# A change to a kernel

A Trainium2 kernel in Tile for eight cores. Each change is traced through the code before it is run; then its result is given, and at the end why.

## The inputs

From the reference program:

~~~python
kernel_name = 'mk_adj_preln_d4_adj_r2_f86ce2'
~~~

The reference program's inputs, by name, type and shape, before any split over the cores:

~~~text
x: bfloat16 [64, 128, 256]
adj: bfloat16 [64, 128, 128]
nodemask: bfloat16 [64, 128]
L0_gnn_Wqk: bfloat16 [256, 512]
L0_gnn_Wv: bfloat16 [256, 256]
L1_gnn_Wq_w: bfloat16 [256, 256]
L1_gnn_Wq_b: bfloat16 [256]
L1_gnn_Wk_w: bfloat16 [256, 256]
L1_gnn_Wk_b: bfloat16 [256]
L1_gnn_Wv_w: bfloat16 [256, 256]
L1_gnn_Wv_b: bfloat16 [256]
L2_gnn_w: bfloat16 [256, 256]
L2_gnn_a: bfloat16 [256]
L3_gnn_W1: bfloat16 [512, 256]
L3_gnn_b1: bfloat16 [512]
L3_gnn_gamma: bfloat16 [512]
L3_gnn_beta: bfloat16 [512]
L3_gnn_W2: bfloat16 [256, 512]
L3_gnn_b2: bfloat16 [256]
~~~

## The kernel

This version passes the check below. Parts that the changes do not touch are left out, as marked.

~~~python
import concourse.bass as bass
from concourse import mybir
from concourse.libnrt import CoreAddress, get_dma_mask_from_physical, logical_to_physical_core_id
ALL8 = ("core_a", "core_b", "hbm")
BF16 = mybir.dt.bfloat16
F32 = mybir.dt.float32
A = mybir.AluOpType
AF = mybir.ActivationFunctionType
EPS = 1e-5
G = 2
NG = 8 // G
D = 256
W = G * 128
SKEW = 4000
def input_shard_spec():
    return {"x": (ALL8, None, None), "adj": (ALL8, None, None), "nodemask": (ALL8, None)}
def flat(t):
    return t[:].rearrange("p a b -> p (a b)")
class Bank:
    def __init__(self, shape, dt):
        self.shape, self.dt = shape, dt
        self.left, self.end, self.slot, self.tile = 0, 0.0, None, None
    def __getitem__(self, idx):
        return self.tile[idx]
class Op:
    def __init__(self, idx, alts, group):
        self.idx, self.alts, self.group = idx, alts, group
        self.preds, self.succs, self.banks = set(), [], []
        self.prio = self.ready = 0.0
        self.eng = self.start = self.end = None
class Plan:
    TAIL = {"T": 200.0, "V": 170.0, "S": 190.0, "P": 130.0}
    SAME = {"T": 0.0, "V": 130.0, "S": 150.0, "P": 60.0}
    def __init__(self):
        self.ops, self.writer, self.readers, self.arrive, self.group = [], {}, {}, {}, 0
    def load(self, key, t):
        self.arrive[key] = t
    def add(self, alts, r=(), w=()):
        op = Op(len(self.ops), alts, self.group)
        for k in r:
            b = k[0] if isinstance(k, tuple) else k
            if k in self.writer:
                op.preds.add(self.writer[k])
            elif k in self.arrive:
                op.ready = max(op.ready, self.arrive[k])
            else:
                raise KeyError(k)
            if isinstance(b, Bank) and b not in op.banks:
                op.banks.append(b)
        for k in w:
            b = k[0] if isinstance(k, tuple) else k
            if isinstance(b, Bank) and b not in op.banks:
                op.banks.append(b)
            if k in self.writer:
                op.preds.add(self.writer[k])
            self.writer[k] = op
        op.preds.discard(op)
        for b in op.banks:
            b.left += 1
        for p in op.preds:
            p.succs.append(op)
        self.ops.append(op)
        return op
    @staticmethod
    def cost(eng, c, t):
        return c * (0.84 if t < 12000 else 0.53) if eng == "T" else c
    def order(self, skew):
        for op in reversed(self.ops):
            c = min(self.cost(e, a[0], 1e9) + self.TAIL[e] for e, a in op.alts.items())
            op.prio = c + max((s.prio for s in op.succs), default=0.0)
        free = {"T": 1000.0, "V": 500.0, "S": 1800.0, "P": 1400.0}
        slots = [0.0] * 8
        held = [False] * 8
        waiting = {op: len(op.preds) for op in self.ops}
        avail = [op for op in self.ops if not op.preds]
        done = []
        def ready_on(op, e):
            t = op.ready
            for p in op.preds:
                t = max(t, p.end + (self.SAME[e] if p.eng == e else self.TAIL[p.eng]))
            return t
        while avail:
            best = {}
            nslot = min((slots[k] for k in range(8) if not held[k]), default=None)
            for op in avail:
                new = [b for b in op.banks if b.slot is None]
                if new and nslot is None:
                    continue
                pick = None
                for e, a in op.alts.items():
                    t = max(free[e], ready_on(op, e), (nslot + 150.0) if new else 0.0)
                    f = t + self.cost(e, a[0], t) * LOAD[e] + self.TAIL[e]
                    if pick is None or f < pick[0]:
                        pick = (f, t, e)
                f, t, e = pick
                rank = op.prio - skew * op.group
                best.setdefault(e, []).append((t, -rank, op.idx, op))
            choice = None
            for e, cands in best.items():
                t0 = min(c[0] for c in cands)
                c = min((c for c in cands if c[0] <= t0 + LOOK), key=lambda c: (c[1], c[2]))
                if choice is None or c[0] < choice[0]:
                    choice = (c[0], e, c[3])
            assert choice is not None, "no PSUM bank can be freed"
            t, e, op = choice
            for b in op.banks:
                if b.slot is None:
                    k = min((k for k in range(8) if not held[k]), key=lambda k: slots[k])
                    b.slot, held[k] = k, True
            op.eng, op.start = e, t
            op.end = free[e] = t + self.cost(e, op.alts[e][0], t)
            for b in op.banks:
                b.left -= 1
                b.end = max(b.end, op.end + self.TAIL[e])
                if b.left == 0:
                    held[b.slot], slots[b.slot] = False, b.end
            avail.remove(op)
            done.append(op)
            for s in op.succs:
                waiting[s] -= 1
                if waiting[s] == 0:
                    avail.append(s)
        assert len(done) == len(self.ops)
        return sorted(done, key=lambda o: (o.start, o.idx))
LOAD = {"T": 1.0, "V": 2.5, "S": 1.8, "P": 1.0}
LOOK = 60.0
def kernel(tc, ins, outs):
    nc = tc.nc
    out = outs[0]
    V, S, P, T = nc.vector, nc.scalar, nc.gpsimd, nc.tensor
    POOL, SP = mybir.EngineType.Pool, mybir.EngineType.SP
    with (
        tc.tile_pool(name="const", bufs=1) as cp,
        tc.tile_pool(name="work", bufs=1) as wp,
        tc.tile_pool(name="psum", bufs=1, space=bass.MemoryType.PSUM) as pp,
    ):
        S.preload_act_table_set("exp_and_others")
        plan = Plan()
        def bank(dt=F32, n=512):
            return Bank([128, n], dt)
        def ctile(shape, name, dt=BF16):
            return cp.tile(shape, dt, name=name)
        def wtile(g, shape, name, dt=BF16):
            return wp.tile(shape, dt, name=f"{name}_{g}")
        def v_ps(n, ptr=0):
            return 65 + 1.042 * n + 60 * ptr
        def v_ps16(n):
            return 65 + 0.521 * n
        def v_fast(n, ptr=0):
            return 67 + 0.27 * n + 60 * ptr
        def v_tt(n):
            return 67 + 0.53 * n
        def a_ps(n, extra=0):
            return 52 + 0.835 * n + 93 * extra
        def a_sb(n, extra=0):
            return 94 + 0.835 * n + 93 * extra
        def p_z(n):
            return 315 + 0.83 * n
        def p_tt(n):
            return 145 + 1.87 * n
        VT = 70
        PT = 148
        xs, adjs = [], []
        for g in range(NG):
            xs.append(wtile(g, [128, G, D], "x0"))
            adjs.append(wtile(g, [128, G, 128], "adj"))
        clock = [1470.0]
        def arrived(key, nbytes):
            clock[0] += max(nbytes / 360.0, 50.0) + 15
            plan.load(key, clock[0] + 920)
        def load_group(g):
            nc.sync.dma_start(xs[g][:], ins["x"][g * G : (g + 1) * G].rearrange("g n d -> n g d"))
            arrived(("x0", g), G * 65536)
            nc.sync.dma_start(adjs[g][:], ins["adj"][g * G : (g + 1) * G].rearrange("g n m -> n g m"))
            arrived(("adj", g), G * 65536)
        def load_w(name, rows, cols):
            t = ctile([128, rows // 128, cols], "w_" + name)
            nc.sync.dma_start(t[:], ins[name][:, :].rearrange("(c p) n -> p c n", p=128))
            arrived(name, rows * cols * 2)
            return t
# ... lines 181 to 183 left out
        def load_row(name, n):
            t = rowbuf[:, used[0] : used[0] + n]
            nc.sync.dma_start(rowbuf[0:1, used[0] : used[0] + n], ins[name][:].rearrange("(o n) -> o n", o=1))
            used[0] += n
            arrived(name, 110000)
            return t
# ... lines 190 to 194 left out
        masks = ctile([G, NG, 128], "masks")
# ... lines 196 to 214 left out
        b2r = load_row("L3_gnn_b2", 256)
        def mm(cols, calls, r, w):
            plan.add({"T": (cols, calls)}, r, w)
        def dve(cost, fn, r, w):
            plan.add({"V": (cost, fn)}, r, w)
        def act(cost, fn, r, w):
            plan.add({"S": (cost, fn)}, r, w)
        def pool(cost, fn, r, w):
            plan.add({"P": (cost, fn)}, r, w)
        def evac(dst, src, n, r, w, relu=False, bf=False):
            if relu:
                fv = lambda: V.tensor_scalar(dst(), src(), 0.0, None, A.max)
            else:
                fv = lambda: V.tensor_copy(dst(), src())
            fs = lambda: S.activation(dst(), src(), AF.Relu if relu else AF.Copy)
            plan.add({"V": (v_ps16(n) if bf else v_ps(n), fv), "S": (a_ps(n), fs)}, r, w)
        def tr(dst, src):
            T.matmul(dst, src, ident[: src.shape[0], : src.shape[0]], is_transpose=True)
        ident = ctile([128, 128], "ident")
        def mk_ident():
            P.memset(ident[:], 1.0)
            P.affine_select(
                out=ident[:], in_=ident[:], compare_op=A.is_equal, fill=0.0, base=0,
                pattern=[[-1, 128]], channel_multiplier=1,
            )
        ones = ctile([128, 256], "ones")
# ... lines 241 to 244 left out
        mhot = ctile([128, NG, G, 128], "mhot")
        pool(800, lambda: P.memset(mhot[:], 0.0), [], ["mhot0"])
        def rep(src, n, rkey, name):
            t = ctile([128, n, 128], name)
            def f(e):
                def go():
                    for k in range(n):
                        e.tensor_copy(t[:, k, :], src[:, k : k + 1].to_broadcast([128, 128]))
                return go
            plan.add({"P": (240 * n, f(P)), "V": (200 * n, f(V))}, [rkey], [name])
            return t
        warm = bank()
        dummy = ctile([128, 512], "dummy")
        pool(300, lambda: P.memset(dummy[:], 0.0), [], ["dummy"])
        def f():
            for _ in range(6):
                T.matmul(warm[:], dummy[:, 0:128], dummy[:], start=True, stop=True)
        mm(6 * 512, f, ["dummy"], [warm])
        def prep_l0():
            wqkT = ctile([128, 4, 256], "wqkT")
            pt = bank(BF16, 1024)
            for h in range(2):
                def f(h=h):
                    for a in (2 * h, 2 * h + 1):
                        for d in range(2):
                            tr(pt[:, a * 256 + d * 128 : a * 256 + (d + 1) * 128], wqk[:, d, a * 128 : (a + 1) * 128])
# ... lines 271 to 274 left out
                )
            m0 = ctile([128, 2, 256], "m0")
            pm = bank()
            def f():
                for d in range(2):
                    for a in range(2):
                        T.matmul(pm[:, d * 256 : (d + 1) * 256], wqkT[:, a, d * 128 : (d + 1) * 128], wqkT[:, 2 + a, :], start=a == 0, stop=a == 1)
            mm(1024, f, [("wqkT", 0), ("wqkT", 1)], [pm])
            evac(lambda: flat(m0), lambda: pm[:], 512, [pm], ["m0"])
            m16 = ctile([G, NG, 128], "m16", F32)
            dve(335, lambda: V.tensor_scalar(m16[:], masks[:], 1.0 / 16.0, None, A.mult), ["masks"], ["m16"])
            pmk = bank(BF16, 1024)
            mm(30, lambda: tr(pmk[:, 0:8], mask8[:]), ["mask8", "ident"], [pmk])
            def f():
                for k in range(G):
                    V.tensor_copy(mhot[:, :, k, k], pmk[:, 0:8].rearrange("p (g k) -> p g k", k=G)[:, :, k])
            dve(140, f, [pmk, "mhot0"], ["mhot"])
            return dict(m0=m0, m16=m16)
        def prep_l1():
            m1 = ctile([128, 2, 256], "m1")
            pm = bank()
            def f():
                for d in range(2):
                    for o in range(2):
                        T.matmul(pm[:, d * 256 : (d + 1) * 256], wq1[:, o, d * 128 : (d + 1) * 128], wk1[:, o, :], start=o == 0, stop=o == 1)
            mm(1024, f, ["L1_gnn_Wq_w", "L1_gnn_Wk_w"], [pm])
            evac(lambda: flat(m1), lambda: pm[:], 512, [pm], ["m1"])
            wv1T = ctile([128, 2, 256], "wv1T")
            pt = bank(BF16, 1024)
            def f():
                for d in range(2):
                    for o in range(2):
                        tr(pt[:, d * 256 + o * 128 : d * 256 + (o + 1) * 128], wv1[:, o, d * 128 : (d + 1) * 128])
            mm(512, f, ["L1_gnn_Wv_w", "ident"], [pt])
            evac(lambda: flat(wv1T), lambda: pt[:, 0:512], 512, [pt], ["wv1T"], bf=True)
            pb = bank()
            def f():
                for o in range(2):
                    T.matmul(pb[:, o : o + 1], bqr[:, o * 128 : (o + 1) * 128], ones[:, 0:1], start=True, stop=True)
                    T.matmul(pb[:, 2 + o : 3 + o], bkr[:, o * 128 : (o + 1) * 128], ones[:, 0:1], start=True, stop=True)
            mm(160, f, ["L1_gnn_Wq_b", "L1_gnn_Wk_b", "ones"], [(pb, "col")])
            bcol = ctile([128, 4], "bcol")
            dve(VT, lambda: V.tensor_copy(bcol[:], pb[:, 0:4]), [(pb, "col")], ["bcol"])
            bqrep = rep(bcol, 2, "bcol", "bqrep")
            def f():
                for o in range(2):
                    T.matmul(pb[:, 256:512], bqrep[:, o, :], wk1[:, o, :], start=o == 0, stop=o == 1)
                for d in range(2):
                    for o in range(2):
                        T.matmul(pb[:, 8 + d : 9 + d], wq1[:, o, d * 128 : (d + 1) * 128], bcol[:, 2 + o : 3 + o], start=o == 0, stop=o == 1)
            mm(700, f, ["bcol", "bqrep", "L1_gnn_Wq_w", "L1_gnn_Wk_w"], [(pb, "cu")])
            def f():
                for o in range(2):
                    T.matmul(pb[:, 10:11], bqrep[:, o, :], bcol[:, 2 + o : 3 + o], start=o == 0, stop=o == 1)
            mm(80, f, ["bcol", "bqrep"], [(pb, "s")])
            crow = ctile([128, 256], "crow")
            dve(331, lambda: V.tensor_scalar(crow[:], pb[:, 256:512], 1.0 / 128.0, None, A.mult), [(pb, "cu")], ["crow"])
            ucol = ctile([128, 3], "ucol", F32)
            dve(VT, lambda: V.tensor_copy(ucol[:], pb[:, 8:11]), [(pb, "cu"), (pb, "s")], ["ucol"])
            pv = bank()
            mm(256, lambda: T.matmul(pv[:, 0:256], ones[:, 0:128], bvr, start=True, stop=True), ["ones", "L1_gnn_Wv_b"], [pv])
            bvb = ctile([128, 256], "bvb")
            evac(lambda: bvb[:], lambda: pv[:, 0:256], 256, [pv], ["bvb"])
            return dict(m1=m1, wv1T=wv1T, bvb=bvb, crow=crow, urep=rep(ucol, 2, "ucol", "urep"), scol=ucol[:, 2:3])
        def prep_l2():
            pa = bank()
            mm(256, lambda: T.matmul(pa[:, 0:256], ones[:, 0:128], ar, start=True, stop=True), ["ones", "L2_gnn_a"], [pa])
            wa = ctile([128, 2], "wa", F32)
            junk = ctile([128, 256], "junk_wa")
            for d in range(2):
                dve(
                    350,
                    lambda d=d: V.tensor_tensor_reduce(junk[:], w2[:, d, :], pa[:, 0:256], 1.0, 0.0, A.mult, A.add, wa[:, d : d + 1]),
                    [pa, "L2_gnn_w"], ["wa"],
                )
            return dict(warep=rep(wa, 2, "wa", "warep"))
        def prep_l3():
# ... lines 352 to 354 left out
                def f(d=d):
                    for h in range(4):
                        tr(pt[:, d * 512 + h * 128 : d * 512 + (h + 1) * 128], w31[:, h, d * 128 : (d + 1) * 128])
                mm(512, f, ["L3_gnn_W1", "ident"], [(pt, d)])
                evac(lambda d=d: w1T[:, d, :], lambda d=d: pt[:, d * 512 : (d + 1) * 512], 512, [(pt, d)], [("w1T", d)], bf=True)
            gsum = ctile([128, 2], "gsum", F32)
            bsum = ctile([128, 2], "bsum", F32)
            wg = ctile([128, 2, 512], "wg")
            wgc = ctile([128, 2, 512], "wgc")
            junk = ctile([128, 512], "junk_wg")
            pga, pbe = bank(), bank()
            mm(512, lambda: T.matmul(pga[:], ones[:, 0:128], gar, start=True, stop=True), ["ones", "L3_gnn_gamma"], [pga])
            mm(512, lambda: T.matmul(pbe[:], ones[:, 0:128], ber, start=True, stop=True), ["ones", "L3_gnn_beta"], [pbe])
            for o in range(2):
                dve(
                    610,
                    lambda o=o: V.tensor_tensor_reduce(wg[:, o, :], w32[:, o, :], pga[:], 1.0, 0.0, A.mult, A.add, gsum[:, o : o + 1]),
                    [pga, "L3_gnn_W2"], [("gsum", o)],
                )
                dve(VT, lambda o=o: V.tensor_scalar(gsum[:, o : o + 1], gsum[:, o : o + 1], 1.0 / 512.0, None, A.mult), [("gsum", o)], [("gmean", o)])
                dve(
                    263, lambda o=o: V.tensor_scalar(wgc[:, o, :], wg[:, o, :], gsum[:, o : o + 1], None, A.subtract),
                    [("gmean", o)], [("wgc", o)],
                )
            w2T = ctile([128, 4, 256], "w2T")
            pt2 = bank(BF16, 1024)
            for k in range(2):
                def f(k=k):
                    for h in (2 * k, 2 * k + 1):
                        for o in range(2):
                            tr(pt2[:, h * 256 + o * 128 : h * 256 + (o + 1) * 128], wgc[:, o, h * 128 : (h + 1) * 128])
                mm(512, f, [("wgc", 0), ("wgc", 1), "ident"], [(pt2, k)])
                evac(
                    lambda k=k: w2T[:, 2 * k : 2 * k + 2, :].rearrange("p a d -> p (a d)"),
# ... lines 389 to 398 left out
            def f():
                for o in range(2):
                    T.matmul(pbt[:, o * 128 : (o + 1) * 128], brep[:, o, :], ident[:], start=True, stop=True)
# ... lines 402 to 404 left out
            return dict(w1T=w1T, w2T=w2T, betaB=betaB)
        def normalize(g, L, x, xk, var, nmean, rk):
            rs = wtile(g, [128, G], f"rstd{L}", F32)
            nm = wtile(g, [128, G], f"nm{L}", F32)
# ... lines 409 to 411 left out
                {"P": (PT, lambda: P.tensor_tensor(nm[:], nmean[:], rs[:], A.mult)),
                 "V": (VT, lambda: V.tensor_tensor(nm[:], nmean[:], rs[:], A.mult))},
                [("rs", L, g)], [("nm", L, g)],
            )
            for i in range(G):
                a = lambda i=i: (z[:, i], x[:, i], rs[:, i : i + 1], nm[:, i : i + 1])
                def fp(a=a):
                    o, x_, r_, n_ = a()
                    P.tensor_scalar(o, x_, r_, n_, A.mult, A.add)
                def fv(a=a):
                    o, x_, r_, n_ = a()
                    V.tensor_scalar(o, x_, r_, n_, A.mult, A.add)
                def fs(a=a):
                    o, x_, r_, n_ = a()
                    S.activation(o, x_, AF.Identity, scale=r_, bias=n_)
                plan.add(
                    {"P": (p_z(D), fp), "V": (v_fast(D, 2), fv), "S": (a_sb(D, 2), fs)},
                    [xk(i), ("rs", L, g), ("nm", L, g)], [("z", L, g, i)],
                )
            return z
        def layernorm_first(g):
            x = xs[g]
            st = wtile(g, [128, G, 6], "bnst", F32)
            mv = wtile(g, [128, G, 2], "mv", F32)
            for i in range(G):
                dve(335, lambda i=i: V.bn_stats(st[:, i], x[:, i]), [("x0", g)], [("st", g, i)])
                dve(75, lambda i=i: V.bn_aggr(mv[:, i], st[:, i]), [("st", g, i)], [("mv", g, i)])
            nmean = wtile(g, [128, G], "nmean0", F32)
            var = wtile(g, [128, G], "var0", F32)
            dve(
                2 * VT,
                lambda: (V.tensor_scalar(var[:], mv[:, :, 1], EPS, None, A.add), V.tensor_scalar(nmean[:], mv[:, :, 0], -1.0, None, A.mult)),
                [("mv", g, i) for i in range(G)], [("var", 0, g)],
            )
            return normalize(g, 0, x, lambda i: ("x0", g), var, nmean, ("var", 0, g))
        def layernorm(g, L, x, s1, s2):
            nmean = wtile(g, [128, G], f"nmean{L}", F32)
            q = wtile(g, [128, G], f"q{L}", F32)
            var = wtile(g, [128, G], f"var{L}", F32)
            ks1 = [("x", L, g, i) for i in range(G)]
            dve(VT, lambda: V.tensor_scalar(nmean[:], s1[:], -1.0 / D, None, A.mult), ks1, [("nmean", L, g)])
            dve(VT, lambda: V.scalar_tensor_tensor(q[:], s1[:], 1.0 / D, nmean[:], A.mult, A.mult), [("nmean", L, g)], [("q", L, g)])
            dve(
                VT, lambda: V.scalar_tensor_tensor(var[:], q[:], EPS, s2[:], A.add, A.add),
                [("q", L, g)] + [("s2", L, g, i) for i in range(G)], [("var", L, g)],
            )
            return normalize(g, L, x, lambda i: ("x", L, g, i), var, nmean, ("var", L, g))
        def residual(g, L, src, scale, x, xk, r):
            xn = wtile(g, [128, G, D], f"x{L}")
            s1 = wtile(g, [128, G], f"s1_{L}", F32)
            s2 = wtile(g, [128, G], f"s2_{L}", F32)
            jk = wtile(g, [128, D], "sqjunk")
# ... lines 464 to 471 left out
                def fs(i=i):
                    S.activation(jk[:], xn[:, i], AF.Square, scale=1.0 / 16.0, accum_out=s2[:, i : i + 1])
                def fv(i=i):
                    V.tensor_tensor_reduce(jk[:], xn[:, i], xn[:, i], 1.0 / 256.0, 0.0, A.mult, A.add, s2[:, i : i + 1])
                plan.add({"S": (a_sb(D, 1), fs), "V": (345, fv)}, [("x", L, g, i)], [("s2", L, g, i)])
            return xn, s1, s2
        def transposed_relu(g, L, z):
            pt = bank(BF16, 1024)
            for i in range(G):
                def f(i=i):
                    for c in range(2):
                        tr(pt[:, c * W + i * 128 : c * W + (i + 1) * 128], z[:, i, c * 128 : (c + 1) * 128])
                mm(256, f, [("z", L, g, i), "ident"], [(pt, i)])
            hT = wtile(g, [128, 2, W], f"hT{L}")
            evac(lambda: flat(hT), lambda: pt[:, 0 : 2 * W], 2 * W, [(pt, i) for i in range(G)], [("hT", L, g)], relu=True, bf=True)
            return hT
# ... lines 488 to 490 left out
                def f(e=e):
                    o = pg[:, e * W : (e + 1) * W]
                    if bias_row is not None:
                        T.matmul(o, bias_row[:, e * 128 : (e + 1) * 128], ones[:, 0:W], start=True, stop=False)
                    for d in range(2):
                        T.matmul(o, m[:, d, e * 128 : (e + 1) * 128], hT[:, d, :], start=bias_row is None and d == 0, stop=d == 1)
# ... lines 497 to 500 left out
        def values(g, L, hT, w, wk, bias_row=None, bk=()):
            pv = bank()
            for i in range(G):
                def f(i=i):
                    o = pv[:, i * D : (i + 1) * D]
                    if bias_row is not None:
                        T.matmul(o, ones[:, 0:128], bias_row, start=True, stop=False)
                    for d in range(2):
                        T.matmul(o, hT[:, d, i * 128 : (i + 1) * 128], w[:, d, :], start=bias_row is None and d == 0, stop=d == 1)
                mm(2 * D + (D if bias_row is not None else 0), f, [("hT", L, g), wk, *bk], [(pv, i)])
            return pv
        def values_sb(g, L, *args):
            pv = values(g, L, *args)
            vs = wtile(g, [128, G, D], f"vs{L}")
            evac(lambda: flat(vs), lambda: pv[:], G * D, [(pv, i) for i in range(G)], [("vs", L, g)])
            return vs
        def graph_structure(g):
            a = adjs[g]
            pt = bank(BF16, 1024)
            def f():
                for i in range(G):
                    tr(pt[:, i * 128 : (i + 1) * 128], a[:, i, :])
            mm(W, f, [("adj", g), "ident"], [pt])
            aT = wtile(g, [128, G, 128], "aT")
            H = wtile(g, [128, G, 128], "H")
            HT = wtile(g, [128, G, 128], "HT")
            evac(lambda: flat(aT), lambda: pt[:, 0:W], W, [pt], [("aT", g)], bf=True)
            dve(135, lambda: V.tensor_scalar(H[:], a[:], 0.0, None, A.not_equal), [("adj", g)], [("H", g)])
            dve(135, lambda: V.tensor_scalar(HT[:], aT[:], 0.0, None, A.not_equal), [("aT", g)], [("HT", g)])
            pd = bank()
            def f():
                for i in range(G):
                    T.matmul(pd[:, i : i + 1], HT[:, i, :], aT[:, i, 0:1], start=True, stop=True)
                    T.matmul(pd[:, G + i : G + i + 1], H[:, i, :], ones[:, 0:1], start=True, stop=True)
                    T.matmul(pd[:, 2 * G + i : 2 * G + i + 1], aT[:, i, :], ones[:, 0:1], start=True, stop=True)
            mm(6 * 50, f, [("H", g), ("HT", g), ("aT", g), "ones"], [(pd, "d")])
            dd = wtile(g, [128, 3 * G], "dd", F32)
            dm = wtile(g, [128, 2 * G], "dm", F32)
            dn = wtile(g, [128, 2 * G], "dn", F32)
            dve(VT, lambda: V.tensor_copy(dd[:], pd[:, 0 : 3 * G]), [(pd, "d")], [("dd", g)])
            dve(VT, lambda: V.tensor_scalar(dm[:], dd[:, 0 : 2 * G], 1.2e-38, None, A.max), [("dd", g)], [("dm", g)])
            dve(94, lambda: V.reciprocal(dm[:], dm[:]), [("dm", g)], [("dr", g)])
            dve(VT, lambda: V.scalar_tensor_tensor(dn[:], dd[:, 0 : 2 * G], 0.0, dm[:], A.is_gt, A.mult), [("dr", g)], [("dn", g)])
            dg = wtile(g, [128, G, 128], "dg")
            BDHT = wtile(g, [128, G, 128], "BDHT")
# ... lines 546 to 548 left out
                    {"P": (340, lambda i=i: P.tensor_scalar(dg[:, i], ident[:], dn[:, i : i + 1], 1.0, A.mult, A.mult)),
                     "V": (163, lambda i=i: V.tensor_scalar(dg[:, i], ident[:], dn[:, i : i + 1], None, A.mult))},
# ... lines 551 to 554 left out
                def fs(c=c):
                    o, s_, p_ = c()
                    S.activation(o, s_, AF.Copy, scale=p_)
                def fv(c=c):
                    o, s_, p_ = c()
                    V.tensor_scalar(o, s_, p_, None, A.mult)
                plan.add({"S": (a_ps(128, 1), fs), "V": (v_ps(128, 1), fv)}, [(p2, i), ("dn", g)], [("BDHT", g, i)])
                mm(128, lambda i=i: T.matmul(p2[:, 256 + i * 128 : 256 + (i + 1) * 128], HT[:, i], BDHT[:, i], start=True, stop=True), [("BDHT", g, i), ("HT", g)], [(p2, "u", i)])
            TT = wtile(g, [128, G, 128], "TT")
            evac(lambda: flat(TT), lambda: p2[:, 256 : 256 + W], W, [(p2, "u", i) for i in range(G)], [("TT", g)])
            return aT, TT, dd[:, 2 * G : 3 * G]
        def layer0(g, z, aT, w):
# ... lines 567 to 569 left out
            for i in range(G):
                def f(i=i):
                    sl = slice(i * 128, (i + 1) * 128)
                    for d in range(2):
                        T.matmul(pS[:, sl], hT[:, d, sl], tT[:, d, sl], start=d == 0, stop=d == 1)
                mm(256, f, [("hT", 0, g), ("gT", 0, g)], [(pS, i)])
            prod = wtile(g, [128, G, 128], "prod")
            dve(335, lambda: V.tensor_tensor(flat(prod), pS[:, 0:W], flat(aT), A.mult), [(pS, 0), (pS, 1), ("aT", g)], [("prod", g)])
            def f():
                for i in range(G):
                    T.matmul(pS[:, 256:384], mhot[:, g, i, :], prod[:, i, :], start=i == 0, stop=i == G - 1)
            mm(256, f, [("prod", g), "mhot"], [(pS, "w")])
            wr = wtile(g, [G, 128], "wr", F32)
            mx = wtile(g, [G, 1], "mx", F32)
            e = wtile(g, [128, 128], "e")
            pool(200, lambda: P.memset(e[:], 0.0), [], [("e0", g)])
            ssum = wtile(g, [G, 1], "ssum", F32)
            rsum = wtile(g, [G, 1], "rsum", F32)
            dgs = wtile(g, [128, G], "dgs")
            pool(100, lambda: P.memset(dgs[:], 0.0), [], [("dgs0", g)])
            dve(
                210,
                lambda: V.tensor_tensor_reduce(wr[:], pS[0:G, 256:384], w["m16"][:, g, :], 1.0, -3e38, A.mult, A.max, mx[:, 0:1]),
                [(pS, "w"), "m16"], [("wr", g)],
            )
            dve(VT, lambda: V.tensor_scalar(mx[:], mx[:], -1.0, None, A.mult), [("wr", g)], [("mx", g)])
            act(390, lambda: S.activation(e[0:G, :], wr[:], AF.Exp, bias=mx[:, 0:1], accum_out=ssum[:, 0:1]), [("mx", g), ("wr", g), ("e0", g)], [("e", g)])
            dve(75, lambda: V.reciprocal(rsum[:], ssum[:]), [("e", g)], [("rsum", g)])
            dve(130, lambda: V.tensor_scalar(dgs[0:G, :], ident[0:G, 0:G], rsum[:, 0:1], None, A.mult), [("rsum", g), "ident", ("dgs0", g)], [("dgs", g)])
            mm(60, lambda: T.matmul(pS[:, 384 : 384 + G], e[:], dgs[:], start=True, stop=True), [("e", g), ("dgs", g)], [(pS, "p")])
            pv = values(g, 0, hT, wv0, "L0_gnn_Wv")
            return residual(
                g, 1, lambda i: pv[:, i * D : (i + 1) * D], lambda i: pS[:, 384 + i : 385 + i], xs[g],
                lambda i: ("x0", g), lambda i: [(pv, i), (pS, "p")],
            )
        def apply_attn(g, L, Em, vs, x, pd, num=None, xk=None):
            pO = bank()
            for i in range(G):
# ... lines 608 to 619 left out
            )
        def mask(g, L, E, aT):
            Em = wtile(g, [128, G, 128], f"Em{L}")
            plan.add(
                {"V": (v_tt(W), lambda: V.tensor_tensor(Em[:], E[:], aT[:], A.mult)),
                 "P": (p_tt(W), lambda: P.tensor_tensor(Em[:], E[:], aT[:], A.mult))},
                [("E", L, g), ("aT", g)], [("Em", L, g)],
            )
            return Em
        def layer1(g, aT, xss, w):
            z = layernorm(g, 1, *xss)
            hT = transposed_relu(g, 1, z)
            gT = proj_T(g, 1, hT, w["m1"], "m1", w["crow"], ["crow", "ones"])
            pS = bank()
            def f():
                for d in range(2):
                    T.matmul(pS[:, 0:W], w["urep"][:, d, :], hT[:, d, :], start=d == 0, stop=False, skip_group_check=True)
            mm(2 * W, f, [("hT", 1, g), "urep"], [(pS, "u")])
            def f():
                for i in range(G):
                    sl = slice(i * 128, (i + 1) * 128)
                    for d in range(2):
                        T.matmul(pS[:, sl], hT[:, d, sl], gT[:, d, sl], start=False, stop=d == 1, skip_group_check=True)
            mm(2 * W, f, [("hT", 1, g), ("gT", 1, g), (pS, "u")], [(pS, "S")])
            E = wtile(g, [128, G, 128], "E1")
            act(a_ps(W), lambda: S.activation(flat(E), pS[:, 0:W], AF.Exp, bias=w["scol"]), [(pS, "S"), "ucol"], [("E", 1, g)])
            Em = mask(g, 1, E, aT)
            vs = values_sb(g, 1, hT, w["wv1T"], "wv1T")
            x = xss[0]
            xb = wtile(g, [128, G, D], "xb")
            for i in range(G):
                plan.add(
                    {"P": (p_tt(D), lambda i=i: P.tensor_tensor(xb[:, i], x[:, i], w["bvb"][:], A.add)),
                     "V": (v_tt(D), lambda i=i: V.tensor_tensor(xb[:, i], x[:, i], w["bvb"][:], A.add))},
                    [("x", 1, g, i), "bvb"], [("xb", g, i)],
                )
            return apply_attn(g, 1, Em, vs, xb, pS, xk=lambda i: ("xb", g, i))
        def layer2(g, aT, xss, w, arow):
            z = layernorm(g, 2, *xss)
            hT = transposed_relu(g, 2, z)
            pA = bank()
            def f():
                for d in range(2):
                    T.matmul(pA[:, 0:W], w["warep"][:, d, :], hT[:, d, :], start=d == 0, stop=False, skip_group_check=True)
                for i in range(G):
                    sl = slice(i * 128, (i + 1) * 128)
                    for d in range(2):
                        T.matmul(pA[:, sl], hT[:, d, sl], w["warep"][:, d, :], start=False, stop=d == 1, skip_group_check=True)
            mm(4 * W, f, [("hT", 2, g), "warep"], [(pA, "S")])
            th = wtile(g, [128, W], "tanh", F32)
            lk = wtile(g, [128, W], "lk", F32)
            E = wtile(g, [128, G, 128], "E2")
            act(a_ps(W), lambda: S.activation(th[:], pA[:, 0:W], AF.Tanh, scale=0.125), [(pA, "S")], [("tanh", g)])
            dve(335, lambda: V.scalar_tensor_tensor(lk[:], th[:], 0.1, th[:], A.mult, A.max), [("tanh", g)], [("lk", g)])
            act(a_sb(W), lambda: S.activation(flat(E), lk[:], AF.Exp, scale=8.0), [("lk", g)], [("E", 2, g)])
            Em = mask(g, 2, E, aT)
            vs = values_sb(g, 2, hT, w2, "L2_gnn_w")
            return apply_attn(g, 2, Em, vs, xss[0], pA, arow)
        def layer3(g, xss, w, TT):
# ... lines 679 to 683 left out
                    {"V": (v_fast(D), lambda i=i: V.tensor_scalar(h[:, i], z[:, i], 0.0, None, A.max)),
                     "S": (a_sb(D), lambda i=i: S.activation(h[:, i], z[:, i], AF.Relu))},
# ... lines 686 to 690 left out
                    {"P": (p_tt(D), lambda i=i: P.tensor_tensor(xh[:, i], x[:, i], h[:, i], A.add)),
                     "V": (v_tt(D), lambda i=i: V.tensor_tensor(xh[:, i], x[:, i], h[:, i], A.add))},
# ... lines 693 to 696 left out
                def f(i=i):
                    for c in range(2):
                        T.matmul(pT[:, c * W + i * 128 : c * W + (i + 1) * 128], h[:, i, c * 128 : (c + 1) * 128], TT[:, i], start=True, stop=True)
# ... lines 700 to 703 left out
            for hh in range(2):
                pr = bank()
                def f(hh=hh, pr=pr):
                    for k in range(2):
                        hc = hh * 2 + k
                        o = pr[:, k * W : (k + 1) * W]
                        T.matmul(o, b1r[:, hc * 128 : (hc + 1) * 128], ones[:, 0:W], start=True, stop=False)
                        for d in range(2):
                            T.matmul(o, w["w1T"][:, d, hc * 128 : (hc + 1) * 128], th[:, d, :], start=False, stop=d == 1)
# ... lines 713 to 716 left out
                )
            rk = [("rT", g, 0), ("rT", g, 1)]
            pg = bank()
            for i in range(G):
                def f(i=i):
                    sl = slice(i * 128, (i + 1) * 128)
                    for hc in range(4):
                        T.matmul(pg[:, 256 + i : 257 + i], rT[:, hc, sl], ones[:, 0:1], start=hc == 0, stop=hc == 3)
                    for hc in range(4):
                        T.matmul(pg[:, sl], rT[:, hc, sl], rT[:, hc, sl], start=hc == 0, stop=hc == 3)
                mm(512 + 200, f, rk + ["ones"], [(pg, i)])
            ss = wtile(g, [128, G], "ss", F32)
            jg = wtile(g, [128, 128], "jg")
            nmu = wtile(g, [128, G], "nmu", F32)
            mq = wtile(g, [128, G], "mq", F32)
            for i in range(G):
                dve(
                    210,
                    lambda i=i: V.tensor_tensor_reduce(jg[:], pg[:, i * 128 : (i + 1) * 128], ident[:], 1.0 / 512.0, EPS, A.mult, A.add, ss[:, i : i + 1]),
                    [(pg, i), "ident"], [("ss", g, i)],
                )
            pgk = [(pg, i) for i in range(G)]
            dve(VT, lambda: V.tensor_scalar(nmu[:], pg[:, 256 : 256 + G], -1.0 / 512.0, None, A.mult), pgk, [("nmu", g)])
            dve(VT, lambda: V.scalar_tensor_tensor(mq[:], pg[:, 256 : 256 + G], 1.0 / 512.0, nmu[:], A.mult, A.mult), pgk + [("nmu", g)], [("mq", g)])
# ... lines 741 to 746 left out
                    {"V": (163, lambda i=i: V.tensor_scalar(TTs[:, i], TT[:, i], rs[:, i : i + 1], None, A.mult)),
                     "P": (340, lambda i=i: P.tensor_scalar(TTs[:, i], TT[:, i], rs[:, i : i + 1], 1.0, A.mult, A.mult)),
                     "S": (a_sb(128, 1), lambda i=i: S.activation(TTs[:, i], TT[:, i], AF.Copy, scale=rs[:, i : i + 1]))},
# ... lines 750 to 754 left out
                def f(i=i):
                    sl = slice(i * 128, (i + 1) * 128)
                    for hc in range(4):
                        T.matmul(pz[:, i * D : (i + 1) * D], rT[:, hc, sl], w["w2T"][:, hc, :], start=hc == 0, stop=hc == 3)
# ... lines 759 to 763 left out
                def f(i=i):
                    y = py[:, i * D : (i + 1) * D]
                    T.matmul(y, ones[:, 0:128], b2r, start=True, stop=False)
                    T.matmul(y, ident[:], xh[:, i], start=False, stop=False)
                    T.matmul(y, TT[:, i], w["betaB"][:], start=False, stop=False)
                    T.matmul(y, TTs[:, i], zz[:, i], start=False, stop=True)
# ... lines 770 to 801 left out
        plan.group = 0
# ... lines 803 to 806 left out
        for g in range(NG):
            plan.group = g
            zs.append(layernorm_first(g))
            gs.append(graph_structure(g))
        for g in range(NG):
            plan.group = g
            aT, TT, arow = gs[g]
            xss = layer0(g, zs[g], aT, p0)
            if preps is None:
                preps = prep_l1(), prep_l2(), prep_l3()
            xss = layer1(g, aT, xss, preps[0])
            xss = layer2(g, aT, xss, preps[1], arow)
            os_.append(layer3(g, xss, preps[2], TT))
        order = plan.order(SKEW)
        todo = {g: G for g in range(NG)}
        last = {op: k[1] for k, op in plan.writer.items() if isinstance(k, tuple) and k[0] == "o"}
        sends = sorted(
            (max(op.end for op, g2 in last.items() if g2 == g) + 100, g) for g in range(NG)
        )
        with tc.collective(replica_groups=[list(range(8))], shared_outs=[gath[:]], sems=NG) as cc:
            with tc.manual_schedule():
                for op in order:
                    while sends and op.start > sends[0][0]:
                        send(cc, sends.pop(0)[1])
                    for b in op.banks:
                        if b.tile is None:
                            b.tile = pp.tile(b.shape, b.dt, name=f"bank{b.slot}")
# ... lines 834 to 837 left out
~~~

## The check

Each version is built for the chip and then run in the instruction-level simulator with its race detector on. The run must end, and the outputs must be finite and agree with the reference within bounds. A version can fail by a data race, a semaphore race, a deadlock, NaN or inf, wrong values, a read of memory that it has not written, or a refusal by the build. The simulator fills memory that was never written with NaN and refuses most reads of bytes that still belong to an earlier tile. Tile gives a tile its slot at its first write; tiles of one tag take their slots in the order in which the code first writes them, while other ready work may be reordered; a deadlock over slots is found when the kernel is built.

## Change 1, to the kernel above

~~~diff
--- before.py
+++ after.py
@@ -1,3 +1,4 @@
+import random
 import concourse.bass as bass
 from concourse import mybir
 from concourse.libnrt import CoreAddress, get_dma_mask_from_physical, logical_to_physical_core_id
@@ -29,14 +30,13 @@
         self.prio = self.ready = 0.0
         self.eng = self.start = self.end = None
 class Plan:
-    TAIL = {"T": 200.0, "V": 170.0, "S": 190.0, "P": 130.0}
-    SAME = {"T": 0.0, "V": 130.0, "S": 150.0, "P": 60.0}
     def __init__(self):
         self.ops, self.writer, self.readers, self.arrive, self.group = [], {}, {}, {}, 0
     def load(self, key, t):
         self.arrive[key] = t
     def add(self, alts, r=(), w=()):
         op = Op(len(self.ops), alts, self.group)
+        op.name = str((w[0][0] if isinstance(w[0], tuple) else w[0]) if not isinstance((w[0][0] if isinstance(w[0], tuple) else w[0]), Bank) else "mm:" + str([k for k in r][:1]))[:22]
         for k in r:
             b = k[0] if isinstance(k, tuple) else k
             if k in self.writer:
@@ -62,39 +62,39 @@
         self.ops.append(op)
         return op
     @staticmethod
-    def cost(eng, c, t):
-        return c * (0.84 if t < 12000 else 0.53) if eng == "T" else c
-    def order(self, skew):
+    def cost(eng, c, rate=0.52):
+        return c * rate if eng == "T" else c
+    def order(self, skew, seed, filler):
+        rng = random.Random(seed)
         for op in reversed(self.ops):
-            c = min(self.cost(e, a[0], 1e9) + self.TAIL[e] for e, a in op.alts.items())
+            c = min(self.cost(e, a[0]) + 160.0 for e, a in op.alts.items())
             op.prio = c + max((s.prio for s in op.succs), default=0.0)
-        free = {"T": 1000.0, "V": 500.0, "S": 1800.0, "P": 1400.0}
-        slots = [0.0] * 8
-        held = [False] * 8
+        rank = {op: op.prio - skew * op.group + NOISE * rng.random() for op in self.ops}
+        free = {"T": 1000.0, "V": 2000.0, "S": 1800.0, "P": 1400.0}
+        slots, held = [0.0] * 8, [False] * 8
         waiting = {op: len(op.preds) for op in self.ops}
         avail = [op for op in self.ops if not op.preds]
         done = []
+        clock = PeClock()
         def ready_on(op, e):
             t = op.ready
             for p in op.preds:
-                t = max(t, p.end + (self.SAME[e] if p.eng == e else self.TAIL[p.eng]))
+                t = max(t, p.end + LAG[p.eng + e])
             return t
         while avail:
             best = {}
             nslot = min((slots[k] for k in range(8) if not held[k]), default=None)
             for op in avail:
-                new = [b for b in op.banks if b.slot is None]
+                new = any(b.slot is None for b in op.banks)
                 if new and nslot is None:
                     continue
                 pick = None
                 for e, a in op.alts.items():
-                    t = max(free[e], ready_on(op, e), (nslot + 150.0) if new else 0.0)
-                    f = t + self.cost(e, a[0], t) * LOAD[e] + self.TAIL[e]
+                    t = max(free[e], ready_on(op, e), (nslot + 50.0) if new else 0.0)
+                    f = t + (clock.peek(t, a[0]) if e == "T" else a[0]) * LOAD[e]
                     if pick is None or f < pick[0]:
                         pick = (f, t, e)
-                f, t, e = pick
-                rank = op.prio - skew * op.group
-                best.setdefault(e, []).append((t, -rank, op.idx, op))
+                best.setdefault(pick[2], []).append((pick[1], -rank[op], op.idx, op))
             choice = None
             for e, cands in best.items():
                 t0 = min(c[0] for c in cands)
@@ -103,15 +103,31 @@
                     choice = (c[0], e, c[3])
             assert choice is not None, "no PSUM bank can be freed"
             t, e, op = choice
+            if e == "T" and filler is not None and nslot is not None:
+                cols = clock.fill(free["T"], t)
+                if cols:
+                    k = min((k for k in range(8) if not held[k]), key=lambda k: slots[k])
+                    if slots[k] + 100 < free["T"]:
+                        f = Op(-1, {"T": (cols, None)}, op.group)
+                        f.name = "fill"
+                        f.eng, f.start = "T", free["T"]
+                        f.end = clock.run(free["T"], cols)
+                        b = Bank([128, 512], F32)
+                        b.slot = k
+                        f.banks = [b]
+                        f.alts["T"] = (cols, lambda b=b, cols=cols: filler(b, cols))
+                        slots[k] = f.end + 200
+                        done.append(f)
+                        t = max(t, f.end)
             for b in op.banks:
                 if b.slot is None:
                     k = min((k for k in range(8) if not held[k]), key=lambda k: slots[k])
                     b.slot, held[k] = k, True
             op.eng, op.start = e, t
-            op.end = free[e] = t + self.cost(e, op.alts[e][0], t)
+            op.end = free[e] = clock.run(t, op.alts[e][0]) if e == "T" else t + op.alts[e][0]
             for b in op.banks:
                 b.left -= 1
-                b.end = max(b.end, op.end + self.TAIL[e])
+                b.end = max(b.end, op.end + 190.0)
                 if b.left == 0:
                     held[b.slot], slots[b.slot] = False, b.end
             avail.remove(op)
@@ -120,8 +136,54 @@
                 waiting[s] -= 1
                 if waiting[s] == 0:
                     avail.append(s)
-        assert len(done) == len(self.ops)
         return sorted(done, key=lambda o: (o.start, o.idx))
+class PeClock:
+    TICK, FIRST, ENTRY = 3413.33, 1900.0, 3060
+    def __init__(self):
+        self.cols = {}
+    def tick(self, t):
+        return int((t - self.FIRST + self.TICK) // self.TICK)
+    def rate(self, k):
+        if self.cols.get(k - 1, 0) < self.ENTRY:
+            return 0.8333
+        return 0.42 if self.cols.get(k - 2, 0) < self.ENTRY else 0.516
+    def walk(self, t, cols, commit):
+        while cols > 0:
+            k = self.tick(t)
+            edge = self.FIRST + k * self.TICK
+            r = self.rate(k)
+            n = min(cols, (edge - t) / r)
+            if commit:
+                self.cols[k] = self.cols.get(k, 0) + n
+            if n < cols and n * r < 1e-6:
+                t = edge + 1e-3
+                continue
+            t += n * r
+            cols -= n
+            if cols > 1e-6:
+                t = edge + 1e-3
+            else:
+                break
+        return t
+    def peek(self, t, cols):
+        return cols * self.rate(self.tick(t))
+    def run(self, t, cols):
+        return self.walk(t, cols, True)
+    def fill(self, t0, t1):
+        if t1 - t0 < 350 or not 3500 < t0 < FILL_UNTIL:
+            return 0
+        k = self.tick(t0)
+        done = (t0 - (self.FIRST + (k - 1) * self.TICK)) / self.TICK
+        if self.cols.get(k, 0) > self.ENTRY * 1.1 * done + 300:
+            return 0
+        return min(512, int((t1 - t0 - 200) / self.rate(k)) // 64 * 64)
+LAG = {
+    "TT": 0.0, "TV": 200.0, "TS": 200.0, "TP": 200.0,
+    "VT": 165.0, "VV": 130.0, "VS": 135.0, "VP": 160.0,
+    "ST": 180.0, "SV": 150.0, "SS": 150.0, "SP": 180.0,
+    "PT": 120.0, "PV": 80.0, "PS": 85.0, "PP": 60.0,
+}
+SEED, NOISE, FILL_UNTIL = 0, 0.0, 45000.0
 LOAD = {"T": 1.0, "V": 2.5, "S": 1.8, "P": 1.0}
 LOOK = 60.0
 def kernel(tc, ins, outs):
@@ -255,7 +317,7 @@
             return t
         warm = bank()
         dummy = ctile([128, 512], "dummy")
-        pool(300, lambda: P.memset(dummy[:], 0.0), [], ["dummy"])
+        pool(455, lambda: P.memset(dummy[:], 0.0), [], ["dummy"])
         def f():
             for _ in range(6):
                 T.matmul(warm[:], dummy[:, 0:128], dummy[:], start=True, stop=True)
@@ -281,15 +343,13 @@
                         T.matmul(pm[:, d * 256 : (d + 1) * 256], wqkT[:, a, d * 128 : (d + 1) * 128], wqkT[:, 2 + a, :], start=a == 0, stop=a == 1)
             mm(1024, f, [("wqkT", 0), ("wqkT", 1)], [pm])
             evac(lambda: flat(m0), lambda: pm[:], 512, [pm], ["m0"])
-            m16 = ctile([G, NG, 128], "m16", F32)
-            dve(335, lambda: V.tensor_scalar(m16[:], masks[:], 1.0 / 16.0, None, A.mult), ["masks"], ["m16"])
             pmk = bank(BF16, 1024)
             mm(30, lambda: tr(pmk[:, 0:8], mask8[:]), ["mask8", "ident"], [pmk])
             def f():
                 for k in range(G):
-                    V.tensor_copy(mhot[:, :, k, k], pmk[:, 0:8].rearrange("p (g k) -> p g k", k=G)[:, :, k])
+                    V.tensor_scalar(mhot[:, :, k, k], pmk[:, 0:8].rearrange("p (g k) -> p g k", k=G)[:, :, k], 1.0 / 16.0, None, A.mult)
             dve(140, f, [pmk, "mhot0"], ["mhot"])
-            return dict(m0=m0, m16=m16)
+            return dict(m0=m0)
         def prep_l1():
             m1 = ctile([128, 2, 256], "m1")
             pm = bank()
@@ -328,7 +388,11 @@
                     T.matmul(pb[:, 10:11], bqrep[:, o, :], bcol[:, 2 + o : 3 + o], start=o == 0, stop=o == 1)
             mm(80, f, ["bcol", "bqrep"], [(pb, "s")])
             crow = ctile([128, 256], "crow")
-            dve(331, lambda: V.tensor_scalar(crow[:], pb[:, 256:512], 1.0 / 128.0, None, A.mult), [(pb, "cu")], ["crow"])
+            plan.add(
+                {"V": (331, lambda: V.tensor_scalar(crow[:], pb[:, 256:512], 1.0 / 128.0, None, A.mult)),
+                 "S": (266, lambda: S.activation(crow[:], pb[:, 256:512], AF.Copy, scale=1.0 / 128.0))},
+                [(pb, "cu")], ["crow"],
+            )
             ucol = ctile([128, 3], "ucol", F32)
             dve(VT, lambda: V.tensor_copy(ucol[:], pb[:, 8:11]), [(pb, "cu"), (pb, "s")], ["ucol"])
             pv = bank()
@@ -371,9 +435,10 @@
                     lambda o=o: V.tensor_tensor_reduce(wg[:, o, :], w32[:, o, :], pga[:], 1.0, 0.0, A.mult, A.add, gsum[:, o : o + 1]),
                     [pga, "L3_gnn_W2"], [("gsum", o)],
                 )
-                dve(VT, lambda o=o: V.tensor_scalar(gsum[:, o : o + 1], gsum[:, o : o + 1], 1.0 / 512.0, None, A.mult), [("gsum", o)], [("gmean", o)])
-                dve(
-                    263, lambda o=o: V.tensor_scalar(wgc[:, o, :], wg[:, o, :], gsum[:, o : o + 1], None, A.subtract),
+                dve(VT, lambda o=o: V.tensor_scalar(gsum[:, o : o + 1], gsum[:, o : o + 1], -1.0 / 512.0, None, A.mult), [("gsum", o)], [("gmean", o)])
+                plan.add(
+                    {"V": (263, lambda o=o: V.tensor_scalar(wgc[:, o, :], wg[:, o, :], gsum[:, o : o + 1], None, A.add)),
+                     "S": (615, lambda o=o: S.activation(wgc[:, o, :], wg[:, o, :], AF.Identity, bias=gsum[:, o : o + 1]))},
                     [("gmean", o)], [("wgc", o)],
                 )
             w2T = ctile([128, 4, 256], "w2T")
@@ -431,6 +496,17 @@
             return z
         def layernorm_first(g):
             x = xs[g]
+            if g >= 2:
+                s1 = wtile(g, [128, G], "s1_0", F32)
+                s2 = wtile(g, [128, G], "s2_0", F32)
+                jk = wtile(g, [128, D], "sqjunk")
+                for i in range(G):
+                    act(400, lambda i=i: S.activation(jk[:], x[:, i], AF.Copy, accum_out=s1[:, i : i + 1]), [("x0", g)], [("x", 0, g, i)])
+                    act(
+                        400, lambda i=i: S.activation(jk[:], x[:, i], AF.Square, scale=1.0 / 16.0, accum_out=s2[:, i : i + 1]),
+                        [("x0", g)], [("s2", 0, g, i)],
+                    )
+                return layernorm(g, 0, x, s1, s2)
             st = wtile(g, [128, G, 6], "bnst", F32)
             mv = wtile(g, [128, G, 2], "mv", F32)
             for i in range(G):
@@ -533,7 +609,7 @@
                     T.matmul(pd[:, i : i + 1], HT[:, i, :], aT[:, i, 0:1], start=True, stop=True)
                     T.matmul(pd[:, G + i : G + i + 1], H[:, i, :], ones[:, 0:1], start=True, stop=True)
                     T.matmul(pd[:, 2 * G + i : 2 * G + i + 1], aT[:, i, :], ones[:, 0:1], start=True, stop=True)
-            mm(6 * 50, f, [("H", g), ("HT", g), ("aT", g), "ones"], [(pd, "d")])
+            mm(150, f, [("H", g), ("HT", g), ("aT", g), "ones"], [(pd, "d")])
             dd = wtile(g, [128, 3 * G], "dd", F32)
             dm = wtile(g, [128, 2 * G], "dm", F32)
             dn = wtile(g, [128, 2 * G], "dn", F32)
@@ -582,15 +658,15 @@
             wr = wtile(g, [G, 128], "wr", F32)
             mx = wtile(g, [G, 1], "mx", F32)
             e = wtile(g, [128, 128], "e")
-            pool(200, lambda: P.memset(e[:], 0.0), [], [("e0", g)])
+            pool(135, lambda: P.memset(e[:], 0.0), [], [("e0", g)])
             ssum = wtile(g, [G, 1], "ssum", F32)
             rsum = wtile(g, [G, 1], "rsum", F32)
             dgs = wtile(g, [128, G], "dgs")
-            pool(100, lambda: P.memset(dgs[:], 0.0), [], [("dgs0", g)])
+            pool(30, lambda: P.memset(dgs[:], 0.0), [], [("dgs0", g)])
             dve(
                 210,
-                lambda: V.tensor_tensor_reduce(wr[:], pS[0:G, 256:384], w["m16"][:, g, :], 1.0, -3e38, A.mult, A.max, mx[:, 0:1]),
-                [(pS, "w"), "m16"], [("wr", g)],
+                lambda: V.tensor_tensor_reduce(wr[:], pS[0:G, 256:384], masks[:, g, :], 1.0, -3e38, A.mult, A.max, mx[:, 0:1]),
+                [(pS, "w"), "masks"], [("wr", g)],
             )
             dve(VT, lambda: V.tensor_scalar(mx[:], mx[:], -1.0, None, A.mult), [("wr", g)], [("mx", g)])
             act(390, lambda: S.activation(e[0:G, :], wr[:], AF.Exp, bias=mx[:, 0:1], accum_out=ssum[:, 0:1]), [("mx", g), ("wr", g), ("e0", g)], [("e", g)])
@@ -724,7 +800,7 @@
                         T.matmul(pg[:, 256 + i : 257 + i], rT[:, hc, sl], ones[:, 0:1], start=hc == 0, stop=hc == 3)
                     for hc in range(4):
                         T.matmul(pg[:, sl], rT[:, hc, sl], rT[:, hc, sl], start=hc == 0, stop=hc == 3)
-                mm(512 + 200, f, rk + ["ones"], [(pg, i)])
+                mm(512 + 110, f, rk + ["ones"], [(pg, i)])
             ss = wtile(g, [128, G], "ss", F32)
             jg = wtile(g, [128, 128], "jg")
             nmu = wtile(g, [128, G], "nmu", F32)
@@ -817,7 +893,9 @@
             xss = layer1(g, aT, xss, preps[0])
             xss = layer2(g, aT, xss, preps[1], arow)
             os_.append(layer3(g, xss, preps[2], TT))
-        order = plan.order(SKEW)
+        def filler(b, cols):
+            T.matmul(b[:, 0:cols], dummy[:, 0:128], dummy[:, 0:cols], start=True, stop=True)
+        order = plan.order(SKEW, SEED, filler)
         todo = {g: G for g in range(NG)}
         last = {op: k[1] for k, op in plan.writer.items() if isinstance(k, tuple) and k[0] == "o"}
         sends = sorted(
~~~

### Trace

1. Diff in order.
- `import random`; `TAIL`/`SAME` give way to `LAG`; `op.name` is added.
- `order` takes a seed and a filler callback, prices PE time with `PeClock`, reuses slots at `nslot + 50`, and inserts filler matmuls into free banks.
- `m16` goes; `mhot` carries the 1/16; layer 0 multiplies by `masks`.
- `crow` and `wgc` may run on ScalarE; `gsum` changes sign.
- `layernorm_first` for g = 2, 3 uses sums with tags `s1_0`, `s2_0`, `q0`, `sqjunk`.
- The remaining hunks change costs only.

2. Names. `op.name` reads `w[0]`; every printed `add` has a nonempty `w`, and a Bank takes the `"mm:"` branch. `LAG[p.eng + e]` needs 16 keys from T, V, S, P; all 16 are listed. Fillers are never predecessors. `rank[op]` covers `self.ops`, and fillers never enter `avail`. `PeClock`, `LAG` and `SEED` are module globals, defined before the call.

3. Does `walk` end? With `tick = floor((t-1900)/3413.33)+1`, `edge` is above `t`. From t = 1800, k = 0 and edge = 1900. At 0.8333, 120 columns fit, t becomes 1900.001, then k = 1. Each turn consumes columns or crosses an edge, so it ends with `t` above its start.

4. Is emission still topological? A consumer starts at or after `p.end + LAG`. The smallest lag is `TT` = 0, but an operation costs at least 30 columns at 0.42, so `p.end > p.start`. The sort by `(start, idx)` puts every writer first, and moving `t` later for a filler preserves this. Hardware ordering then comes from dependency tracking, not from the modelled times.

5. Bank reuse without a filler. The op starts at `nslot + 50` or later, and `slots[k]` is the old bank's last end plus 190. Only T operations first-write a bank. Example: last reader ends at 6000, slot is 6190, new write at 6240 or later. All accesses of the old tile are emitted before the new tile's first write, so no cyclic wait arises over `bank{slot}`.

6. Bank reuse with a filler. `t` was computed from the old `nslot`, but the filler then changes `slots[k]`; can the op take a bank whose last reader comes later?
- First kind of trip: free T = 5000, t = 5600, rate 0.8333: 400/0.8333 = 480 columns, rounded down to 448, f.end = 5373, slot = 5573. The op takes the minimum slot, at most 5573, below t.
- If the rate falls across an edge, f.end may pass t. Then t = f.end and the chosen slot is at most t + 200. Its last access ended at slot - 190, at most t + 10. The smallest printed T cost, 30 columns at 0.42, is 12.6, so that access starts before t. If the slot is the filler's own, the filler starts at the old free T, also before t.
- The filler's own predecessor is closed by `slots[k] + 100 < free["T"]`; a held bank is excluded by `if not held[k]`.
- Middle and last fillers follow the same rule; none starts at 45000 or later.

7. Filler operands. Destination is PSUM `b[:, 0:cols]`, F32, with cols at most 512, one bank. The operands are bf16 SBUF, `dummy[:, 0:128]` and `dummy[:, 0:cols]`. `cols` is a multiple of 64 and zero is skipped. It is the shape of the warm-up matmul. `start=True` clears `has_written` over its bank. The Trainium skill's PSUM page limits that clearing to the one bank. Layer 1's open group from `(pS, "u")` to `(pS, "S")` lives in a held bank, so a filler between them leaves it intact. `lambda b=b, cols=cols` binds early.

8. Who writes `dummy` before the first filler? The filler has no plan edge to `"dummy"`. It is legal only once `free["T"] > 3500`, hence after some T operation. The dummy rank is about 455 + 160 + 1597 + 160 = 2372, so Pool may do `mhot` (800), four `e` memsets (540), four `dgs` memsets (120) and ident first. From 1400 that gives 2860 plus the ident cost that is left out, roughly 3300 to 3500. A filler also needs an idle gap of 350 after 3500, and the warm-up occupies PE soon after dummy. If dummy starts before the filler, it is emitted first and tracking orders the rest, even if it ends later. The margin looks positive but thin, because the costs at lines 241 to 244 are not printed. This stays an open risk.

9. Could the assertion "no PSUM bank can be freed" fire? Fillers never set `held`, so they do not consume planner banks. The new ranking could hold different banks; with noise 0 the order is fixed, but it cannot be settled by hand. Group skew 4000 still favours finishing earlier groups. Nothing printed forces it.

10. Mask algebra. Before: sum(mask·prod) × mask/16. After: sum(mask/16·prod) × mask. A power-of-two scale is exact in bf16 here. `masks[:, g, :]` is [2,128] SBUF and the other input is `pS[0:G, 256:384]`, so one PSUM tensor input. The `["masks"]` key existed for the removed op. Printed uses of `mhot` are only in layer 0; lines 770 to 801 are not visible.

11. Weights. `gsum` becomes -mean, and `A.add` or `Identity` with that bias gives wg - mean on both engines. The gmean key precedes the readers. `crow` with `AF.Copy` and a float scale matches the multiply. ScalarE may read PSUM, and it writes SBUF here.

12. First layernorm, g = 2. `s1` is the sum, and `s2` = sum((x/16)²) = mean square for D = 256. `q` = -mean², var = q + EPS + s2, correct. Keys `("x", 0, g, i)` and `("s2", 0, g, i)` are written before `layernorm` registers reads. g = 3 is identical; g = 0, 1 keep bn_stats. Accumulators are F32.

13. Tag `sqjunk_g`, one slot, now has an extra first tile. Its writes feed s1 and s2, then var, rs, z, hT, values and the residual `("x", 1, g, i)`, which precedes the next tile's first write. For both i, hT waits on both z. The release chain closes without a cycle. The four ScalarE writes to one junk tile are tracked, and nobody reads it.

14. Space: `m16` frees 2048 bytes per partition; additions are a few small padded columns. `send` fires after the group's last op end plus 100, unchanged.

15. Weighing: arithmetic, tags, accumulation groups and bank reuse all hold. The riskiest new access is the filler's read of `dummy`, resting on its start beyond 3500 against Pool's early memset rather than on a plan edge. Next is the unsimulated bank-hold assertion. Neither is shown to fail, so the forecast is a pass.

Verdict before the run: it passes the check (chance of passing: 84 in 100).

### Result

The version passed the check.

## Why change 1 passed

A near version read memory that it had not written, or went out of bounds:

~~~text
concourse.bass_interp.WorkerFailure: Worker process crashed during simulation: 2 (exit code 1), 3 (exit code 1), 4 (exit code 1), 5 (exit code 1), 6 (exit code 1)
Worker 2 raised RuntimeError: Attempt to read data for sbuf tensor dummy_154 (id: 29) accessed memory that's uninitialized
(The other workers' errors are in this exception's `raised`, and on stderr.)
~~~

From that version to this one:

~~~diff
--- before.py
+++ after.py
@@ -171,5 +171,5 @@
         return self.walk(t, cols, True)
     def fill(self, t0, t1):
-        if t1 - t0 < 350 or t0 > FILL_UNTIL:
+        if t1 - t0 < 350 or not 3500 < t0 < FILL_UNTIL:
             return 0
         k = self.tick(t0)
~~~

The riskiest new access is the filler's `T.matmul(b[:, 0:cols], dummy[:, 0:128], dummy[:, 0:cols], ...)`. The filler is `Op(-1, ...)` with no `preds`, so nothing in the plan places it after `P.memset(dummy[:], 0.0)`. Operations are emitted sorted by `(o.start, o.idx)`, and a read can depend only on writes emitted before it.

The near version had `t0 > FILL_UNTIL` as its only bound on the start. At the first T operation `free["T"]` is 1000, while Pool is first free at 1400. A T operation that needs a Pool result or a load leaves a gap above 350, bank slots at 0 satisfy `slots[k] + 100 < free["T"]`, and at rate 0.8333 a gap of 627 or more gives `cols` = 512. The filler then starts at 1000, sorts before the memset (1400 or later), and reads unwritten bytes. The message names that tensor: "sbuf tensor dummy_154 ... uninitialized".

The passing version requires `not 3500 < t0 < FILL_UNTIL` to be false, so no filler starts at 3500 or earlier. This is a threshold in modelled time rather than an edge. It works because the memset is emitted before the first filler in this fixed schedule; tracking then orders the real execution. The deciding rule, that a plain matmul's read of memory never written is refused, comes from the check and the message.

On a chip. No chip run of this version is shown, and a pass in the simulator leaves that open.

The trace in hindsight. The forecast was right. Step 8 decided it: it saw that the filler has no edge to `"dummy"` and rests on the 3500 bound. Its sums recount: 455 + 160 + 1597 + 160 = 2372, and 1400 + 800 + 540 + 120 = 2860. Step 8 left the margin open because the Pool cost of ident sits in left-out lines; the pass settles that no filler in this schedule reads `dummy` before the memset. Step 9 left open whether the bank assertion could fire; the pass settles that too. Step 10's view of `mhot` leans partly on lines not printed.

To carry over. When a scheduler inserts filler work outside its dependency graph, check that each operand's first writer is emitted before the earliest possible filler; compare that filler's start bound with the writer's earliest and latest modelled start.
